# A change to a kernel

A Trainium2 kernel in raw Bass. Each change is traced through the code before it is run; then its result is given, and at the end why.

## The inputs

The reference program's inputs, by name, type and shape:

~~~text
x: float32 [16, 256, 512]
ctx_2048: float32 [16, 256, 512]
L0_attn_Wq: float32 [512, 512]
L0_attn_bq: float32 [512]
L0_attn_Wk: float32 [512, 512]
L0_attn_bk: float32 [512]
L0_attn_Wv: float32 [512, 512]
L0_attn_bv: float32 [512]
L0_attn_Wo: float32 [512, 512]
L0_attn_bo: float32 [512]
L0_attn_slopes: float32 [16]
L0_xattn_ssm_kernel: float32 [32, 512]
L0_xattn_D: float32 [32]
L0_ffn_router_gate: float32 [8, 512]
L0_ffn_expert_gate_up: float32 [8, 512, 512]
L0_ffn_expert_down: float32 [8, 256, 512]
~~~

## The kernel

This version passes the check below. Parts that the changes do not touch are left out, as marked.

~~~python
from contextlib import ExitStack
import concourse.bass as bass
from concourse import mybir
F32 = mybir.dt.float32
F32R = mybir.dt.float32r
BF16 = mybir.dt.bfloat16
I32 = mybir.dt.int32
U32 = mybir.dt.uint32
ALU = mybir.AluOpType
ACT = mybir.ActivationFunctionType
AX_X = mybir.AxisListType.X
P = 128
EPS = 1e-5
ds = bass.ds
# ... lines 15 to 17 left out
def wait_apart(engine, semaphore, value, passed):
    engine.wait_ge(semaphore, value)
    engine.sem_inc(passed, 1)
def reciprocal_sqrt(pool, out, variance, var_eps, scratch, step, count, done, passed):
    pool.tensor_scalar(var_eps, variance, EPS, None, ALU.add).then_inc(step, 1)
    wait_apart(pool, step, count + 1, passed)
    pool.tensor_scalar(out.bitcast(I32), var_eps.bitcast(I32), -0.5, RSQRT_MAGIC, ALU.mult, ALU.add).then_inc(step, 1)
    n = 2
    for i in range(NEWTON_STEPS):
        wait_apart(pool, step, count + n, passed)
        pool.tensor_tensor(scratch, var_eps, out, ALU.mult).then_inc(step, 1)
        wait_apart(pool, step, count + (n + 1), passed)
        pool.tensor_tensor(scratch, scratch, out, ALU.mult).then_inc(step, 1)
        wait_apart(pool, step, count + (n + 2), passed)
        pool.tensor_scalar(scratch, scratch, -0.5, 1.5, ALU.mult, ALU.add).then_inc(step, 1)
        wait_apart(pool, step, count + (n + 3), passed)
        last = pool.tensor_tensor(out, out, scratch, ALU.mult)
# ... lines 35 to 38 left out
def build_decoder(nc, x, ctx_t, wq_t, bq, wk_t, bk, wv_t, bv, wo_t, bo, slopes,
                  ssm_kernel, ssm_d, router_t, gate_up, down, out):
    B, T, E = x.shape
# ... lines 42 to 44 left out
    EC = E // P
# ... lines 46 to 48 left out
    SH = ssm_kernel.shape[0]
    SD = T // SH
    NE = router_t.shape[1]
    FI = down.shape[1]
    assert TT == 2 and EC == 4 and HPC == 4 and H == 16 and SD == 8 and B % 2 == 0
    x_tiles = x.rearrange("b (t p) e -> p (b t) e", p=P)
    out_tiles = out.rearrange("b (t p) e -> p (b t) e", p=P)
    with ExitStack() as whole:
        def sem(name):
            return whole.enter_context(nc.semaphore(name))
        def sbuf(name, shape, dt=F32, scope=whole):
            return scope.enter_context(nc.sbuf_tensor(name, shape, dt))
        def psum(name, shape, scope):
            return scope.enter_context(nc.psum_tensor(name, shape, F32))
        passed = sem("passed")
# ... lines 64 to 69 left out
        GB = B // 2
        GT = GB * TT
# ... lines 72 to 75 left out
        with ExitStack() as later:
            ctx_g = sbuf("ctx_g", [P, EC, GB * T], scope=later)
            x_res = sbuf("x_res", [P, NT, E], scope=later)
        x1_load = [sem(f"x1_load{g}") for g in range(2)]
        ctx_load = sem("ctx_load")
# ... lines 81 to 84 left out
        kernel_pad = nc.dram_tensor("kernel_pad", [SH, P + E], F32)
# ... lines 86 to 90 left out
        TABLE_ROWS = NE * N_TOK + NE * P
        row_table = nc.dram_tensor("row_table", [TABLE_ROWS, PAIR_ROW], F32)
        xn_rows = nc.dram_tensor("xn_rows", [N_TOK, E], F32)
        with ExitStack() as scope:
            def sb(name, shape, dt=F32):
                return sbuf(name, shape, dt, scope)
# ... lines 97 to 118 left out
            kernel_row = sb("kernel_row", [SH, P + E])
            d_col = sb("d_col", [SH, 1])
# ... lines 121 to 209 left out
            def is_first(k, par, h=0):
                return isinstance(k, int) and k == 0 and par == 0 and h < 2
            def steps(eng, emit):
                emit(0, 0, False, True, True)
                emit(0, 1, True, True, True)
                with eng.Fori(1, B // 2 - 1) as k:
# ... lines 216 to 221 left out
            def _(sp):
                def load_x(k, par):
                    b = batch(k, par)
                    if not (isinstance(k, int) and k == 0):
                        sp.wait_ge(xn_ready, b * TT - TT)
                        sp.wait_ge(bias_added, b * TT - TT)
                    sp.dma_start(x_in[par][:], x_tiles[:, ds(b * TT, TT), :]).then_inc(x_load[par], 16)
                def store_x1(k, par):
                    b = batch(k, par)
                    sp.wait_ge(x1_ready, b * TT + TT)
                    sp.dma_start(x1_tiles[:, ds(b * TT, TT), :], x_mid[par][:]).then_inc(x1_stored[par], 16)
# ... lines 233 to 251 left out
                def stack(k, par, r, q_part):
# ... lines 253 to 255 left out
                    to, parts = (q_stack, (q_hi, q_lo, q_hi)) if q_part else (k_stack, (k_hi, k_hi, k_lo))
                    for n, part in enumerate(parts):
                        sp.dma_start(to[n * DH:n * DH + DH, r, :, :].bitcast(F32),
# ... lines 259 to 279 left out
                for par in range(2):
                    sp.wait_ge(x1_stored[par], GB // 2 * 16)
                sp.wait_ge(free_rows_store, 16)
                sp.dma_start(ctx_g[:], ctx_view[:, :, 0:GB * T]).then_inc(ctx_load, 16)
# ... lines 284 to 290 left out
            def _(pool):
# ... lines 292 to 304 left out
                def add_output_bias(k, par):
# ... lines 306 to 308 left out
                    if not (isinstance(k, int) and k == 0):
                        wait_apart(pool, x1_stored[par], k * 16, passed)
                        wait_apart(pool, x1_stats, b * TT - TT, passed)
                    for tt in range(TT):
                        pool.tensor_tensor(x_mid[par][:, tt, :], x_in[par][:, tt, :], bo_row[:], ALU.add)\
# ... lines 314 to 316 left out
                def widen_inverses(k, par):
# ... lines 318 to 321 left out
                    for tt in range(TT):
                        last = pool.tensor_copy(inv_wide[:, tt, :].rearrange("p (h d) -> p h d", d=DH),
                                                inv_sum[:, tt, :].unsqueeze(2).to_broadcast([P, H, DH]))
# ... lines 325 to 335 left out
                pool.wait_ge(x1_moments, GB)
# ... lines 337 to 339 left out
            def _(pe):
# ... lines 341 to 353 left out
                def q_or_k(k, par, half, c, w, done, inverses_read):
# ... lines 355 to 359 left out
                    elif c == 0:
# ... lines 361 to 369 left out
                def token_rows(rows, w, tt, piece):
                    for e in (2 * piece, 2 * piece + 1):
                        for x_part, w_part in PARTS:
                            last = pe.matmul(ps_proj[:, tt, :], rows[x_part][:, e, tt * P:tt * P + P], w[w_part][:, e, :],
# ... lines 374 to 384 left out
                def spread_inverses(k, par, used_by):
                    pe.wait_ge(inv_wide_ready, batch(k, par) + 1)
                    for half in range(2):
                        if used_by == "x":
                            pe.wait_ge(xt_kept, batch(k, par) * 4 + (2 * 4 + 2 * half + 2))
                        elif used_by == "v":
# ... lines 391 to 442 left out
                def step(k, par, has_before, has_after, has_after_next):
                    b, prev, nxt = batch(k, par), before(k, par), after(k, par)
                    for h in range(H):
                        if h + 2 < H:
                            scores(k, par, h + 2)
                        elif has_after:
# ... lines 449 to 465 left out
                        elif h == 0 and has_before:
# ... lines 467 to 481 left out
                spread_inverses(B // 2 - 1, 1, "rows")
# ... lines 483 to 485 left out
            def _(dve):
# ... lines 487 to 494 left out
                def normalise(k, par, tt):
                    dve.wait_ge(rstd_ready, batch(k, par) + 1)
                    dve.tensor_scalar(xn[:, tt, :], x_in[par][:, tt, :], moments[:, tt, 0:1], rstd[:, tt:tt + 1],
                                      ALU.subtract, ALU.mult).then_inc(xn_ready, 1)
# ... lines 499 to 504 left out
                def keep_q_lo(k, par, half):
                    n = batch(k, par) * (2 * EC) + half * 4
                    for c in range(2):
                        f = 2 * half + c
                        dve.wait_ge(q_kept, n + (2 + c))
                        dve.scalar_tensor_tensor(q_lo[:, f, :], ps_proj[:, half, c * T:c * T + T], bq_col[:, f:f + 1],
                                                 q_hi[:, f, :], ALU.add, ALU.subtract).then_inc(q_kept, 1)
                def keep_k_lo(k, par, half):
                    n = batch(k, par) * (2 * EC) + half * 4
                    for c in range(2):
                        f = 2 * half + c
                        dve.wait_ge(k_kept, n + (2 + c))
                        dve.scalar_tensor_tensor(k_lo[:, f, :], ps_proj[:, half, c * T:c * T + T], bk_col[:, f:f + 1],
                                                 k_hi[:, f, :], ALU.add, ALU.subtract).then_inc(k_kept, 1)
                def head_alibi(k, par, h):
                    if not is_first(k, par, h):
                        dve.wait_ge(max_ready, head(k, par, h) - 1)
                    dve.tensor_scalar(alibi[h % 2][:], dist_neg[:], slope_scaled[:, HEADS[h]:HEADS[h] + 1], None,
                                      ALU.mult).then_inc(alibi_ready, 1)
                def score_max(k, par, h):
# ... lines 525 to 529 left out
                    for tt in range(TT):
                        last = dve.tensor_tensor_reduce(neg_scores[h % 2][:, tt, :], ps_scores[h % 2][:, tt, :],
                                                        alibi[h % 2][:, P - P * tt:P - P * tt + T], -Q_SCALE, 3e38,
                                                        ALU.add, ALU.min, neg_max[par][:, h, tt:tt + 1])
# ... lines 534 to 544 left out
                def normalise_o(k, par):
                    b = batch(k, par)
                    for half in range(2):
                        dve.wait_ge(pv_ready, b * HPC + 2 * half + 2)
                        dve.wait_ge(inv_kept, b * 2 + (half + 1))
                        dve.tensor_tensor(o_norm[:, 2 * half:2 * half + 2, :], ps_o[:, 2 * half:2 * half + 2, :],
                                          inv_b[:, 2 * half:2 * half + 2, :], ALU.mult).then_inc(o_kept, 1)
                def keep_o_lo(k, par):
                    for r in range(HPC):
                        dve.wait_ge(o_hi_kept, batch(k, par) * HPC + (r + 1))
                        dve.scalar_tensor_tensor(o_t[1][:, r, :], o_norm[:, r, :], bv_col[:, r:r + 1], o_t[0][:, r, :],
                                                 ALU.add, ALU.subtract).then_inc(o_lo_kept, 1)
                def add_attention(k, par, tt):
# ... lines 558 to 560 left out
                    dve.tensor_tensor(x_mid[par][:, tt, :], ps_proj[:, tt, :], x_mid[par][:, tt, :],
                                      ALU.add).then_inc(x1_ready, 1)
                def x1_statistics(k, par, tt):
# ... lines 564 to 572 left out
                    dve.tensor_copy(all_moments[:, ds(b * TT, TT), :], x1_moments_of[:]).then_inc(x1_moments, 1)
                def step(k, par, has_before, has_after, has_after_next):
                    prev, nxt = before(k, par), after(k, par)
                    for h in range(H):
                        if h + 1 < H:
                            score_max(k, par, h + 1)
                        elif has_after:
# ... lines 580 to 582 left out
                        elif has_after:
# ... lines 584 to 632 left out
                dve.tensor_scalar(dist_neg[:], dist[:], -1.0, None, ALU.mult).then_inc(alibi_step, 1)
                dve.wait_ge(alibi_step, 2)
                dve.tensor_tensor(dist_neg[:], dist_neg[:], dist[:], ALU.min).then_inc(alibi_step, 1)
                dve.tensor_scalar(slope_scaled[:], slope_row[:], 1 / Q_SCALE, None, ALU.mult).then_inc(alibi_step, 1)
                dve.tensor_tensor(kernel_row[:, P:P + 1], kernel_row[:, P:P + 1], d_col[:],
                                  ALU.add).then_inc(kernel_ready, 2)
# ... lines 639 to 662 left out
            def _(act):
                def keep_t_hi(k, par):
                    for half in range(2):
# ... lines 666 to 668 left out
                        act.activation(xn_t[0][:, 2 * half:2 * half + 2, :], ps_proj[:, half, :], ACT.Copy)\
                            .then_inc(xt_kept, 1)
                def keep_v(k, par, tt):
                    act.wait_ge(v_done, batch(k, par) * TT + (tt + 1))
                    act.activation(v[par][:, tt, :], ps_proj[:, tt, :], ACT.Copy).then_inc(v_kept, 1)
# ... lines 674 to 705 left out
                def keep_probs_t(k, par, h):
# ... lines 707 to 710 left out
                    act.activation(probs_t[h % (2 * HPC)][:], ps_probs_t[h % 2][:], ACT.Copy).then_inc(probs_t_kept[h % 2], 1)
                def keep_inverses(k, par):
                    for half in range(2):
                        act.wait_ge(inv_spread, batch(k, par) * 2 + (half + 1))
                        act.activation(inv_b[:, 2 * half:2 * half + 2, :], ps_proj[:, half, :], ACT.Copy)\
# ... lines 716 to 721 left out
                def step(k, par, has_before, has_after, has_after_next):
                    prev, nxt = before(k, par), after(k, par)
                    for h in range(H):
                        if h == 0 and has_before and H - 1 not in VECTOR_HEADS:
                            keep_probs_t(*prev, H - 1)
                        if h and h - 1 not in VECTOR_HEADS:
                            keep_probs_t(k, par, h - 1)
                        if h + 1 < H:
                            exponentials(k, par, h + 1)
                        elif has_after:
                            exponentials(*nxt, 0)
                        if has_before and h == SPREAD_SLOT:
                            keep_inverses(*prev)
                        if has_before and h == NORM_SLOT:
                            keep_o_hi(*prev)
                        if has_after and h == 0:
                            keep_t_hi(*nxt)
                        for half in range(2):
                            if has_after and h == V_SLOTS[2 * half + 1]:
                                keep_v(*nxt, half)
                            if has_after and h == Q_SLOTS[2 * half + 1]:
                                keep_q_hi(*nxt, half)
                            if has_after and h == K_SLOTS[2 * half + 1]:
                                keep_k_hi(*nxt, half)
                for dst, src in ((bq_col, bq), (bk_col, bk)):
                    act.dma_start(dst[:], src).then_inc(small_load, 16)
                for dst, src in ((bo_row, bo), (slope_row, slopes)):
                    act.dma_start(dst[:], src.partition_broadcast(P)).then_inc(small_load, 16)
                by_quad = bv.rearrange("(c r d) -> c d r", c=EC, r=HPC)
                for c in range(EC):
                    act.dma_start(bv_col[c * DH:c * DH + DH, :], by_quad[c], allow_slow_non_contiguous=True)\
                        .then_inc(small_load, 16)
                act.dma_start(d_col[:], ssm_d.rearrange("(h o) -> h o", o=1)).then_inc(small_load, 16)
                act.dma_start(kernel_row[:, P:], ssm_kernel).then_inc(small_load, 16)
                halves = [(w, half) for w in (wq, wk, wv, wo) for half in range(2)]
                def split_hi(n):
                    w, half = halves[n]
                    act.wait_ge(w_load[n % WEIGHT_BUFS], n // WEIGHT_BUFS * 16 + (EC * 16 if w is wo else 16))
                    act.activation(w[0][:, 2 * half:2 * half + 2, :], w_in[n % WEIGHT_BUFS][:], ACT.Copy)\
                        .then_inc(w_hi_ready, 1)
                split_hi(0)
                split_hi(1)
                keep_t_hi(0, 0)
                split_hi(2)
                split_hi(3)
                act.wait_ge(small_load, 16 * SMALL_LOADS)
                for half in range(2):
                    keep_q_hi(0, 0, half)
                split_hi(4)
                split_hi(5)
                for half in range(2):
                    keep_k_hi(0, 0, half)
                for tt in range(TT):
                    keep_v(0, 0, tt)
                split_hi(6)
                split_hi(7)
                exponentials(0, 0, 0)
                act.wait_ge(w_ready, 8)
                act.wait_ge(free_rows_store, 16)
                act.wait_ge(alibi_step, 4)
                steps(act, step)
                if H - 1 not in VECTOR_HEADS:
                    keep_probs_t(B // 2 - 1, 1, H - 1)
                keep_inverses(B // 2 - 1, 1)
# ... lines 786 to 797 stand in the diff
            sbuf("ctx_g_place", [P, EC, GB * T])
            sbuf("x_res_place", [P, NT, E])
# ... lines 800 to 806 stand in the diff
            c_rstd_step = sem("c_rstd_step")
            c_rstd = sem("c_rstd")
            c_xn = sem("c_xn")
            c_xt_done = sem("c_xt_done")
# ... lines 811 to 817 stand in the diff
            x2_ready = sem("x2_ready")
            x2_stats = sem("x2_stats")
            x2_moments = sem("x2_moments")
# ... lines 821 to 832 stand in the diff
            def _(sp):
                for g in range(2):
                    if g:
                        sp.wait_ge(pairs_ready, SH)
                        sp.dma_start(ctx_g[:], ctx_view[:, :, GB * T:]).then_inc(ctx_load, 16)
                    with sp.Fori(0, SH // TAP_BUFS) as k:
                        for r in range(TAP_BUFS):
                            sp.wait_ge(y_ready, k * TAP_BUFS + (g * SH + r + 1 - TAP_BUFS + Y_START))
                            sp.dma_start(taps[r][:], skewed[ds(k * TAP_BUFS + r, 1), :, :].rearrange("o p c -> p (o c)"))\
# ... lines 842 to 858 stand in the diff
                        form_pairs(g, 0, par)
                    if g == 0:
                        reciprocal_sqrt(pool, all_rstd[:, GT:NT], all_moments[:, GT:NT, 1], var_eps[:, GT:NT],
                                        newton[:, GT:NT], c_rstd_step, 0, c_rstd, passed)
                    with pool.Fori(1, SH // 2) as k:
                        for par in range(2):
                            form_pairs(g, k, par)
                            fold(g, k - 1, par)
                    for par in range(2):
                        fold(g, SH // 2 - 1, par)
                pool.wait_ge(x2_moments, GT)
                reciprocal_sqrt(pool, all_rstd[:, 0:GT], all_moments[:, 0:GT, 1], var_eps[:, 0:GT],
                                newton[:, 0:GT], x2_rstd_step, 0, x2_rstd, passed)
            @block.tensor
            def _(pe):
                pe.sem_inc(y_ready, Y_START)
                pe.sem_inc(c_xt_done, XT_DONE_START)
                def x_transposes(g, k, par):
                    n = k * 2 + (par + g * GB)
                    pe.wait_ge(c_xn, n * TT + TT)
                    pe.wait_ge(c_xt_kept, n + (1 - 2 + XT_START))
                    for c in range(EC):
                        for tt in range(TT):
                            last = pe.transpose(ps_y[par][:, c, tt * P:tt * P + P], xn_g[par][:, tt, c * P:c * P + P],
                                                ident[:])
                    last.then_inc(c_xt_done, 1)
                def convolve(g, k, r):
                    h = k * TAP_BUFS + (r + g * SH)
# ... lines 887 to 897 stand in the diff
                    if g:
                        pe.wait_ge(x2_ready, GT + X2_START)
                    with pe.Fori(0, GB // 2) as k:
                        for par in range(2):
                            x_transposes(g, k, par)
                    pe.wait_ge(c_xt_kept, (g + 1) * GB + XT_START)
                    with pe.Fori(0, SH // TAP_BUFS) as k:
                        for r in range(TAP_BUFS):
                            convolve(g, k, r)
                    pe.wait_ge(z_ready, (g + 1) * SH + Z_START)
                    for t in range(GT):
                        bank = ps_y[t % 8 // EC][:, t % EC, :]
                        pe.wait_ge(x2_ready, g * GT + t + 1 - 8 + X2_START)
                        for c in range(EC):
                            last = pe.transpose(bank[:, c * P:c * P + P], q_g[:, c, t * P:t * P + P], ident[:])
                        last.then_inc(zt_done, 1)
# ... lines 914 to 920 stand in the diff
                            act.wait_ge(c_xt_done, n + 1 + XT_DONE_START)
                            if g:
                                act.wait_ge(zt_done, GT)
                            act.activation(q_g[:, :, ds(k * (2 * T) + par * T, T)], ps_y[par][:, :, 0:T], ACT.Copy)\
# ... lines 925 to 935 stand in the diff
                    n = k * 2 + (par + g * GB)
                    dve.wait_ge(c_xt_done, n + (1 - 2 + XT_DONE_START))
                    for tt in range(TT):
                        t = n * TT + tt
# ... lines 940 to 964 stand in the diff
                    if g:
                        dve.wait_ge(c_rstd, 1)
                    with dve.Fori(0, GB // 2) as k:
                        for par in range(2):
                            normalise(g, k, par)
                    if g:
                        dve.wait_ge(x2_ready, GT + X2_START)
                        for t in range(GT + 1):
                            if t < GT:
                                dve.bn_stats(all_stats[:, t, :], x_res[:, t, :]).then_inc(x2_stats, 1)
                            if t:
                                dve.wait_ge(x2_stats, t)
                                dve.bn_aggr(all_moments[:, t - 1, :], all_stats[:, t - 1, :]).then_inc(x2_moments, 1)
# ... lines 978 to 990 stand in the diff
                        dve.tensor_tensor(x_res[:, n, :], ps_y[t % 8 // EC][:, t % EC, :], x_res[:, n, :],
                                          ALU.add).then_inc(x2_ready, 1)
        BATCH = 4
        N_BATCHES = NT // BATCH
        ROUNDS = N_BATCHES // 2
        RING = 12
        BUFS = 4
        ROW_BUFS = 6
        AHEAD = 5
        ROUTE_OPS = 24
        assert NE == 8 and N_TILES % RING == 0 and N_BATCHES % 2 == 0 and ROUNDS >= 2 and RING % BUFS == RING % ROW_BUFS == 0
        with ExitStack() as scope:
            def sb(name, shape, dt=F32):
                return sbuf(name, shape, dt, scope)
            w_gu_lo = sb("w_gu_lo", [P, NE, EC, 2 * FI], F32R)
            w_gu = (w_gu_hi, w_gu_lo)
            w_router = sb("w_router", [P, EC, NE])
            tile_expert_i = sb("tile_expert_i", [P, N_TILES], I32)
            tile_row_i = sb("tile_row_i", [P, N_TILES], I32)
            tile_wait_i = sb("tile_wait_i", [P, N_TILES], I32)
            def sb_in(part, name, shape, dt=F32):
                return sbuf(name, shape, dt, part)
            with ExitStack() as routing:
                xn_c = [sb_in(routing, f"xn_c{i}", [P, E]) for i in range(2 * BATCH)]
                w_half = [sb_in(routing, f"w_half{i}", [P, 2, 2 * FI]) for i in range(2)]
                xt_c = [sb_in(routing, f"xt_c{i}", [P, EC, P]) for i in range(2)]
                backward_i = sb_in(routing, "backward_i", [P, NE], I32)
                backward = sb_in(routing, "backward", [P, NE])
                first_row_i = sb_in(routing, "first_row_i", [P, NE], I32)
                first_row = sb_in(routing, "first_row", [P, NE])
                pair_i = sb_in(routing, "pair_i", [P, NT, TOP, 2], I32)
                pair = sb_in(routing, "pair", [P, NT, TOP, 2])
                ones_b = sb_in(routing, "ones_b", [P, P], BF16)
                before_b = sb_in(routing, "before_b", [P, P], BF16)
                best = [sb_in(routing, f"best{i}", [P, BATCH]) for i in range(TOP)]
                is_best = sb_in(routing, "is_best", [P, BATCH, NE])
                rest = sb_in(routing, "rest", [P, BATCH, NE])
                which = sb_in(routing, "which", [P, BATCH])
                one_hot = sb_in(routing, "one_hot", [P, BATCH, TOP, NE])
                chosen_b = sb_in(routing, "chosen_b", [P, BATCH, NE], BF16)
                ratio = [sb_in(routing, f"ratio{i}", [P, BATCH]) for i in range(2)]
                ratio_sum = sb_in(routing, "ratio_sum", [P, BATCH])
                place = sb_in(routing, "place", [P, BATCH, NE])
                place_of = sb_in(routing, "place_of", [P, BATCH, TOP, NE])
                position = sb_in(routing, "position", [P, BATCH, TOP])
                batch_sum = sb_in(routing, "batch_sum", [P, NE])
                lane_sum = sb_in(routing, "lane_sum", [P, NE])
                lane_sum_b = sb_in(routing, "lane_sum_b", [P, NE], BF16)
                pair_rows = [sb_in(routing, f"pair_rows{i}", [P, BATCH, TOP, PAIR_ROW]) for i in range(2)]
                dest = [sb_in(routing, f"dest{i}", [P, BATCH, TOP], U32) for i in range(2)]
                tiles_i = sb_in(routing, "tiles_i", [P, NE], I32)
                tiles_f = sb_in(routing, "tiles_f", [P, NE])
                tile_end = sb_in(routing, "tile_end", [P, NE])
                ones_f = sb_in(routing, "ones_f", [P, NE])
                tile_iota_i = sb_in(routing, "tile_iota_i", [P, N_TILES], I32)
                tile_iota = sb_in(routing, "tile_iota", [P, N_TILES])
                turn_i = sb_in(routing, "turn_i", [P, N_TILES], I32)
                turn_f = sb_in(routing, "turn_f", [P, N_TILES])
                new_expert = sb_in(routing, "new_expert", [P, N_TILES])
                tile_past = sb_in(routing, "tile_past", [P, N_TILES, NE])
                tile_expert = sb_in(routing, "tile_expert", [P, N_TILES])
                tile_start = sb_in(routing, "tile_start", [P, N_TILES])
# ... lines 1053 to 1109 left out
            y_ready = sem("y_row_ready")
            y_scattered = [sem(f"y_scattered{i}") for i in range(BUFS)]
            x2_stored = sem("x2_stored")
            NT_START, ST_LO_START, HIDDEN_START, DOWN_START, Y_START, KEPT_START = 2, 2, 2, 2, 2, 1
# ... lines 1114 to 1117 left out
            def row(tile, t):
                return tile[:, ds(t, 1), :].rearrange("p o e -> p (o e)")
            def first_round(k):
                return isinstance(k, int) and k == 0
            def rounds(eng, n, per_round, emit):
                for k in (0, None, n - 1):
                    if k is None and n == 2:
                        pass
                    elif k is None:
                        with eng.Fori(1, n - 1) as k:
# ... lines 1128 to 1148 left out
            def split_lo(eng, half, e):
                lo, hi = [w[:, ds(e, 1), 2 * half:2 * half + 2, :].rearrange("p o c f -> p (o c) f")
# ... lines 1151 to 1158 left out
            def _(sp):
# ... lines 1160 to 1177 left out
                def load_pairs(kk, r, last):
                    n = tile_no(kk, r)
                    if not first_round(kk):
                        wait_apart(sp, y_ready, n + 1 - RING + Y_START, passed)
                        wait_apart(sp, pair_load[r], kk * 16, passed)
                    first = sp.value_load(tile_row_i[0:1, ds(n, 1)], min_val=0, max_val=TABLE_ROWS - P)
                    sp.dma_start(pair_row[r][:], row_table[ds(first, P), :]).then_inc(pair_load[r], 16)
# ... lines 1185 to 1188 left out
            def _(pool):
# ... lines 1190 to 1210 left out
                def scatter_pairs(k, par, last):
                    wait_apart(pool, pair_rows_ready, batch_no(k, par) + 1, passed)
                    for i in range(BATCH):
                        for s in range(TOP):
                            pool.indirect_dma_start(
                                out=row_table[:, :], out_offset=bass.IndirectOffsetOnAxis(ap=dest[par][:, i, s:s + 1], axis=0),
# ... lines 1217 to 1227 left out
                def gather(kk, r):
# ... lines 1229 to 1232 left out
                    pool.indirect_dma_start(
                        out=srow[r % ROW_BUFS][:], out_offset=None, in_=xn_rows[:, :],
                        in_offset=bass.IndirectOffsetOnAxis(ap=take[r][:, 0:1], axis=0), bounds_check=N_TOK - 1,
                        oob_is_err=False).then_inc(row_load[r % ROW_BUFS], 16)
                def tile_step(kk, r, last):
# ... lines 1238 to 1240 left out
                    if one_back:
                        landed = pool.value_load(tile_wait_i[0:1, ds(tile_no(kk, r) - 1, 1)], min_val=16,
                                                 max_val=N_TILES // BUFS * 16)
                    wait_apart(pool, y_ready, tile_no(kk, r) + 1 + Y_START, passed)
# ... lines 1245 to 1248 left out
                    elif r:
                        wait_apart(pool, y_scattered[r - 1], 16, passed)
                    pool.indirect_dma_start(
                        out=out_rows, out_offset=bass.IndirectOffsetOnAxis(ap=back[r][:, 0:1], axis=0),
                        in_=y_row[r % BUFS][:], in_offset=None, bounds_check=N_TOK - 1,
                        oob_is_err=False, compute_op=ALU.add).then_inc(y_scattered[r % BUFS], 16)
# ... lines 1255 to 1262 left out
            def _(pe):
                pe.sem_inc(down_done, DOWN_START)
# ... lines 1265 to 1282 left out
                def rank(k, par):
# ... lines 1284 to 1288 left out
                    pe.matmul(ps_rank[:, 0:cols], ones_b[:], lane_sum_b[:].unsqueeze(1).to_broadcast([P, BATCH, NE]),
                              start=False, stop=True).then_inc(ranked, 1)
                def route_step(k, par, last):
                    for i in range(BATCH):
                        if i + 1 < BATCH:
                            n_transposes(k, par, i + 1)
                        elif not last:
# ... lines 1296 to 1314 left out
                def expert(kk, r):
                    return pe.value_load(tile_expert_i[0:1, ds(tile_no(kk, r), 1)], min_val=0, max_val=NE - 1)
                def gate_and_up(kk, r, e):
# ... lines 1318 to 1320 left out
                    for c in range(EC):
                        for x_part, w_part in ((0, 0), (0, 1), (1, 0)):
                            last = pe.matmul(ps_gu[:, r % 2, :], st[r % 2][x_part][:, c, :],
                                             w_gu[w_part][:, ds(e, 1), c, :].rearrange("p o f -> p (o f)"),
                                             start=(c == 0 and w_part == x_part == 0), stop=(c == EC - 1 and x_part == 1))
                    last.then_inc(gu_done, 1)
                def h_transposes(kk, r):
                    n = tile_no(kk, r)
                    pe.wait_ge(hidden_ready, n + 1 + HIDDEN_START)
                    pe.wait_ge(ht_kept, n + KEPT_START)
# ... lines 1331 to 1333 left out
                def down_rows(kk, r, e):
                    n = tile_no(kk, r)
                    pe.wait_ge(ht_kept, n + 1 + KEPT_START)
                    pe.wait_ge(y_ready, n + 1 - 2 + Y_START)
                    for c in range(FC):
                        last = pe.matmul(ps_down[:, r % 2, :], hidden_t[r % 2][:, c, :],
                                         w_down[:, ds(e, 1), c, :].rearrange("p o f -> p (o f)"),
# ... lines 1341 to 1361 left out
            def _(act):
                act.sem_inc(nt_kept, NT_START)
                act.sem_inc(y_ready, Y_START)
                def split_hi(e):
                    act.wait_ge(x2_stored, e * 16 + 16)
                    for half in range(2):
                        act.wait_ge(w_half_load[half], e * 16 + 16)
                        act.activation(w_gu_hi[:, ds(e, 1), 2 * half:2 * half + 2, :].rearrange("p o c f -> p (o c) f"),
                                       w_half[half][:], ACT.Copy).then_inc(w_gu_hi_ready, 1)
# ... lines 1371 to 1373 left out
                def route_step(k, par, last):
                    for i in range(BATCH):
# ... lines 1376 to 1380 left out
                        act.dma_start(xn_view[:, ds(t, 1), :], xn_c[buf][:].unsqueeze(1)).then_inc(n_stored[buf], 16)
                        act.wait_ge(nt_done, t + 1)
                        act.activation(xt_c[i % 2][:], ps_x[:, i % 2, :], ACT.Copy).then_inc(nt_kept, 1)
# ... lines 1384 to 1392 left out
                def keep_st(kk, r):
                    act.wait_ge(st_done, tile_no(kk, r) + 1)
                    act.activation(st[r % 2][0][:], ps_x[:, r % 2, :], ACT.Copy).then_inc(st_hi_kept, 1)
# ... lines 1396 to 1400 left out
                def weigh(kk, r):
# ... lines 1402 to 1405 left out
                    act.activation(y_row[r % BUFS][:], ps_down[:, r % 2, :], ACT.Copy,
                                   scale=pair_row[r][:, SCORE:SCORE + 1]).then_inc(y_ready, 1)
# ... lines 1408 to 1418 left out
            def _(dve):
                dve.sem_inc(hidden_ready, HIDDEN_START)
                dve.sem_inc(ht_kept, KEPT_START)
                dve.sem_inc(st_lo_kept, ST_LO_START)
                def n_rows(k, par):
                    for i in range(BATCH):
# ... lines 1425 to 1429 left out
                        dve.tensor_scalar(xn_c[buf][:], row(x_res, t), all_moments[:, ds(t, 1), 0], all_rstd[:, ds(t, 1)],
                                          ALU.subtract, ALU.mult).then_inc(n_ready, 1)
                def route_batch(k, par):
# ... lines 1433 to 1438 left out
                    def by_token(tile):
                        return tile[:].unsqueeze(2).to_broadcast([P, BATCH, NE])
                    logit = ps_logit[par][:, 0:BATCH * NE].rearrange("p (t n) -> p t n", n=NE)
                    numbers = backward[:].unsqueeze(1).to_broadcast([P, BATCH, NE])
                    wait_apart(dve, logits_done, b + 1, passed)
                    for s, values in enumerate((logit, rest[:])):
                        chain(dve.tensor_reduce(best[s][:], values, AX_X, ALU.max))
                        chain(dve.tensor_tensor(is_best[:], values, by_token(best[s]), ALU.is_equal))
                        chain(dve.tensor_tensor(is_best[:], is_best[:], numbers, ALU.mult))
                        chain(dve.tensor_reduce(which[:], is_best[:], AX_X, ALU.max))
                        chain(dve.tensor_tensor(one_hot[:, :, s, :], numbers, by_token(which), ALU.is_equal))
                        if s == 0:
                            chain(dve.scalar_tensor_tensor(rest[:], one_hot[:, :, 0, :], -3.0e38, logit, ALU.mult, ALU.add))
                            dve.sem_inc(logits_read, 1)
                    dve.tensor_tensor(chosen_b[:], one_hot[:, :, 0, :], one_hot[:, :, 1, :], ALU.add).then_inc(chosen_ready, 1)
# ... lines 1454 to 1462 left out
                    run(dve.tensor_copy(pair_rows[par][:, :, :, 0:2], pair[:, ds(b * BATCH, BATCH), :, :]))
                    wait_apart(dve, ratio_ready, b + 1, passed)
                    added = run(dve.tensor_scalar(ratio_sum[:], ratio[par][:], 1.0, None, ALU.add))
                    wait_apart(dve, ranked, b + 1, passed)
                    placed = run(dve.tensor_tensor(place[:], ps_rank[:, 0:BATCH * NE].rearrange("p (t n) -> p t n", n=NE),
                                                   first_row[:].unsqueeze(1).to_broadcast([P, BATCH, NE]), ALU.add))
# ... lines 1469 to 1471 left out
                    for s in range(TOP):
                        picked = run(dve.tensor_tensor(place_of[:, :, s, :], place[:], one_hot[:, :, s, :], ALU.mult))
                    need(first_score)
                    run(dve.tensor_tensor(pair_rows[par][:, :, 1, SCORE], ratio[par][:], pair_rows[par][:, :, 0, SCORE],
                                          ALU.mult))
                    need(picked)
                    positioned = run(dve.tensor_reduce(position[:], place_of[:], AX_X, ALU.add))
                    in_batch = run(dve.tensor_reduce(batch_sum[:], chosen_b[:].rearrange("p t n -> p n t"), AX_X, ALU.add))
# ... lines 1480 to 1482 left out
                    in_all = run(dve.tensor_tensor(lane_sum[:], lane_sum[:], batch_sum[:], ALU.add))
                    need(destined)
                    dve.sem_inc(pair_rows_ready, 1)
                    need(in_all)
                    need(run(dve.tensor_copy(lane_sum_b[:], lane_sum[:])))
                    dve.sem_inc(summed, 1)
                    assert steps[0] <= ROUTE_OPS
                    dve.sem_inc(route, ROUTE_OPS - steps[0])
# ... lines 1491 to 1507 left out
                for n, (to, of) in enumerate(((backward, backward_i), (first_row, first_row_i), (pair, pair_i),
                                              (tile_iota, tile_iota_i), (turn_f, turn_i))):
                    dve.tensor_copy(to[:], of[:]).then_inc(const_step, 1)
# ... lines 1511 to 1519 left out
                chain(dve.tensor_scalar(tiles_i[:], ps_count[:, 0:NE], float(P - 1), None, ALU.add))
                chain(dve.tensor_scalar(tiles_i[:], tiles_i[:], 7, None, ALU.arith_shift_right))
                chain(dve.tensor_copy(tiles_f[:], tiles_i[:]))
                chain(dve.tensor_tensor_scan(tile_end[:], ones_f[:], tiles_f[:], 0.0, ALU.mult, ALU.add))
                chain(dve.tensor_tensor(tile_past[:], tile_iota[:].unsqueeze(2).to_broadcast([P, N_TILES, NE]),
                                        tile_end[:].unsqueeze(1).to_broadcast([P, N_TILES, NE]), ALU.is_ge))
                chain(dve.tensor_reduce(tile_expert[:], tile_past[:], AX_X, ALU.add))
                chain(dve.tensor_tensor(tile_past[:], tile_past[:], tiles_f[:].unsqueeze(1).to_broadcast([P, N_TILES, NE]),
                                        ALU.mult))
                chain(dve.tensor_reduce(tile_start[:], tile_past[:], AX_X, ALU.add))
                chain(dve.tensor_tensor(tile_iota[:], tile_iota[:], tile_start[:], ALU.subtract))
                chain(dve.tensor_scalar(tile_iota[:], tile_iota[:], float(P), None, ALU.mult))
                chain(dve.scalar_tensor_tensor(tile_start[:], tile_expert[:], float(N_TOK), tile_iota[:], ALU.mult, ALU.add))
# ... lines 1533 to 1537 left out
                dve.scalar_tensor_tensor(tile_wait_i[:, 0:N_TILES - 1], new_expert[:, 0:N_TILES - 1], 16.0,
                                         turn_f[:, 0:N_TILES - 1], ALU.mult, ALU.add).then_inc(tiles_known, 1)
# ... lines 1540 to 1553 left out
                def gated(kk, r):
                    dve.wait_ge(silu_ready, tile_no(kk, r) + 1)
                    dve.tensor_tensor(hidden[r % 2][:], ps_gu[:, r % 2, FI:2 * FI], silu_g[r % 2][:], ALU.mult)\
# ... lines 1557 to 1575 left out
def kernel(x, ctx_2048, L0_attn_Wq, L0_attn_bq, L0_attn_Wk, L0_attn_bk, L0_attn_Wv, L0_attn_bv,
# ... lines 1577 to 1581 left out
    B, T, E = x.shape
# ... lines 1583 to 1606 left out
~~~

## The check

Each version is built for the chip and then run in the instruction-level simulator with its race detector on. The run must end, and the outputs must be finite and agree with the reference within bounds. A version can fail by a data race, a semaphore race, a deadlock, NaN or inf, wrong values, a read of memory that it has not written, or a refusal by the build. The simulator fills memory that was never written with NaN and refuses most reads of bytes that still belong to an earlier tile. The race detector takes semaphore waits and drains, with what follows from them, as order. Queue order serves between TensorE's matmuls and transposes, except in the row-tile case below; on another engine it does not order a compute instruction's write after an earlier compute instruction's read, whatever the distance. It also counts as data races, when nothing orders them, two engines on one PSUM bank and 32-partition quadrant, reads included; two matmuls from different row tiles of one tiling mode into one bank and quadrant; and two Pool instructions in which different Q7 cores both read or both write the same 16 partitions, the cores being counted from each operand's start partition. A wait on an engine's compute instruction covers its earlier compute instructions. Most reads of SBUF or PSUM bytes last written under another tensor's name are refused, padding included.

## Change 1, to the kernel above

~~~diff
--- before.py
+++ after.py
@@ -786,12 +786,9 @@
                 keep_o_hi(B // 2 - 1, 1)
         PAIRS = SD * (SD + 1) // 2
         TAP_BUFS = 4
-        FOLD = 2
-        def pair_segments():
-            segments = [(0, 0, 0, SD)]
-            for d in range(1, SD // 2):
-                segments += [(d * SD, 0, d, SD - d), (d * SD + SD - d, SD - d, 0, d)]
-            return segments + [(SD // 2 * SD, 0, SD // 2, SD // 2)]
+        HALF = SD // 2
+        ROW = SD + HALF - 1
+        ROWS = HALF * ROW + SD
         with ExitStack() as scope:
             def sb(name, shape, dt=F32):
                 return sbuf(name, shape, dt, scope)
@@ -800,7 +797,10 @@
             q_g = sb("q_g", [P, EC, GB * T])
             taps = [sb(f"taps{i}", [P, E]) for i in range(TAP_BUFS)]
             pairs = [sb(f"pairs{i}", [P, EC, GB, PAIRS]) for i in range(2)]
-            prods = [sb(f"prods{i}", [P, EC, GB, SD, SD]) for i in range(2)]
+            prods = [sb(f"prods{i}", [P, EC * GB, SD, SD]) for i in range(2)]
+            y_rows = [sb(f"y_rows{i}", [P, EC * GB, ROWS]) for i in range(2)]
+            q_ring = [sb(f"q_ring{i}", [P, EC * GB, 2 * SD]) for i in range(2)]
+            ctx_ring = [sb(f"ctx_ring{i}", [P, EC * GB, 2 * SD]) for i in range(2)]
             xn_g = [sb(f"xn_g{i}", [P, TT, E]) for i in range(2)]
             ps_y = [psum(f"ps_y{i}", [P, EC, E], scope) for i in range(2)]
             tap_load = [sem(f"tap_load{i}") for i in range(TAP_BUFS)]
@@ -811,7 +811,10 @@
             c_xt_kept = sem("c_xt_kept")
             pairs_ready = sem("pairs_ready")
             y_ready = sem("y_ready")
+            ctx_ring_ready = sem("ctx_ring_ready")
+            y_kept = sem("y_kept")
             prods_ready = sem("prods_ready")
+            halved = sem("halved")
             folded = sem("folded")
             z_ready = sem("z_ready")
             zt_done = sem("zt_done")
@@ -821,12 +824,19 @@
             x2_rstd_step = sem("x2_rstd_step")
             x2_rstd = sem("x2_rstd")
             Y_START, PRODS_START, XT_START, X2_START = TAP_BUFS, 2, 2, 8
-            Z_START, XT_DONE_START = 2, 2
+            Z_START, XT_DONE_START, KEPT_START = 2, 2, 2
             def by_head(tile):
                 return tile[:, :, :].rearrange("p m (b s i) -> p m b s i", b=GB, s=SH)
             def head_of(tile, h, i, n):
                 v = by_head(tile)[:, :, :, ds(h, 1), i:i + n]
                 return v.rearrange("p m b s i -> p m b (s i)")
+            def by_lane(tile, h):
+                v = tile[:, :, :].rearrange("p m (b s i) -> p (m b) s i", b=GB, s=SH)[:, :, ds(h, 1), :]
+                return v.rearrange("p n s i -> p n (s i)")
+            def turned(tile, n):
+                return bass.AP(tensor=tile, offset=0, ap=[[EC * GB * 2 * SD, P], [2 * SD, EC * GB], [1, n], [1, SD]])
+            def main_rows(tile, n):
+                return bass.AP(tensor=tile, offset=0, ap=[[EC * GB * ROWS, P], [ROWS, EC * GB], [ROW, n], [1, SD]])
             skewed = bass.AP(tensor=kernel_pad, offset=1, ap=[[P + E, SH], [1, P], [1, E]])
             block = scope.enter_context(nc.Block())
             @block.sync
@@ -842,17 +852,25 @@
                                 .then_inc(tap_load[r], 16)
             @block.gpsimd
             def _(pool):
+                pool.sem_inc(z_ready, Z_START)
                 def form_pairs(g, k, par):
                     pool.wait_ge(y_ready, k * 2 + (g * SH + par + 1 - 2 + Y_START))
-                    for col, i, j, n in pair_segments():
-                        last = pool.tensor_tensor(pairs[par][:, :, :, col:col + n],
-                                                  head_of(ctx_g, k * 2 + par, i, n),
-                                                  head_of(ctx_g, k * 2 + par, j, n), ALU.mult)
-                    last.then_inc(pairs_ready, 1)
+                    wait_apart(pool, ctx_ring_ready, k * 2 + (g * SH + par + 1), passed)
+                    own = by_lane(ctx_g, k * 2 + par)
+                    to = pairs[par][:, :, :, :].rearrange("p m b q -> p (m b) q")
+                    pool.tensor_tensor(to[:, :, 0:HALF * SD].rearrange("p n (d i) -> p n d i", i=SD),
+                                       own.unsqueeze(2).to_broadcast([P, EC * GB, HALF, SD]),
+                                       turned(ctx_ring[par], HALF), ALU.mult)
+                    pool.tensor_tensor(to[:, :, HALF * SD:PAIRS], own[:, :, 0:HALF], own[:, :, HALF:SD], ALU.mult)\
+                        .then_inc(pairs_ready, 1)
                 def fold(g, k, par):
-                    wait_apart(pool, prods_ready, k * 2 + (g * SH + par + 1 + PRODS_START), passed)
-                    first = prods[par][:, :, :, :, 0:FOLD]
-                    pool.tensor_tensor(first, first, prods[par][:, :, :, :, SD - FOLD:SD], ALU.add).then_inc(folded, 1)
+                    h = k * 2 + (g * SH + par)
+                    wait_apart(pool, halved, h + 1, passed)
+                    pool.tensor_tensor(prods[par][:, :, 0:2, :], prods[par][:, :, 0:2, :], prods[par][:, :, 2:4, :], ALU.add)\
+                        .then_inc(folded, 1)
+                    wait_apart(pool, folded, h + 1, passed)
+                    pool.tensor_tensor(by_lane(q_g, k * 2 + par), prods[par][:, :, 0, :], prods[par][:, :, 1, :], ALU.add)\
+                        .then_inc(z_ready, 1)
                 for g in range(2):
                     pool.wait_ge(ctx_load, 16 * g + 16)
                     for par in range(2):
@@ -887,11 +905,12 @@
                     par = r % 2
                     pe.wait_ge(pairs_ready, h + 1)
                     pe.wait_ge(tap_load[r], k * 16 + (g * (SH // TAP_BUFS) * 16 + 16))
-                    pe.wait_ge(prods_ready, h + (1 - 2 + PRODS_START))
+                    pe.wait_ge(y_kept, h + (1 - 2 + KEPT_START))
                     for lc in range(EC):
                         for mc in range(lc + 1):
                             block_cols = (lc - mc) * P
-                            last = pe.matmul(ps_y[par][:, lc, 0:GB * PAIRS], taps[r][:, block_cols:block_cols + P],
+                            last = pe.matmul(ps_y[par][:, lc, :].rearrange("p (b q) -> p b q", b=GB)[:, :, 0:PAIRS],
+                                             taps[r][:, block_cols:block_cols + P],
                                              pairs[par][:, mc, :, :], start=(mc == 0), stop=(mc == lc))
                     last.then_inc(y_ready, 1)
                 for g in range(2):
@@ -914,7 +933,34 @@
             @block.scalar
             def _(act):
                 act.sem_inc(c_xt_kept, XT_START)
+                act.sem_inc(y_kept, KEPT_START)
+                def ring_of(to, tile, h):
+                    return act.activation(to[:].rearrange("p n (u i) -> p n u i", u=2),
+                                          by_lane(tile, h).unsqueeze(2).to_broadcast([P, EC * GB, 2, SD]), ACT.Copy)
+                def turn_ctx(g, k, par):
+                    if not (isinstance(k, int) and k == 0):
+                        act.wait_ge(pairs_ready, k * 2 + (g * SH + par - 1))
+                    elif g:
+                        act.wait_ge(pairs_ready, SH)
+                    ring_of(ctx_ring[par], ctx_g, k * 2 + par).then_inc(ctx_ring_ready, 1)
+                def keep_y(g, k, par):
+                    h = k * 2 + (par + g * SH)
+                    act.wait_ge(prods_ready, h + (1 - 2 + PRODS_START))
+                    ring_of(q_ring[par], q_g, k * 2 + par)
+                    act.wait_ge(y_ready, h + (1 + Y_START))
+                    y = ps_y[par][:].rearrange("p c (b q) -> p (c b) q", b=GB)
+                    near = y[:, :, 0:HALF * SD].rearrange("p n (d i) -> p n d i", i=SD)
+                    rows = y_rows[par]
+                    whole_rows = rows[:, :, 0:HALF * ROW].rearrange("p n (d r) -> p n d r", r=ROW)
+                    act.activation(whole_rows[:, :, :, 0:SD], near, ACT.Copy)
+                    act.activation(whole_rows[:, :, 0:HALF - 1, SD:ROW], near[:, :, 1:HALF, SD - HALF + 1:SD], ACT.Copy)
+                    act.activation(rows[:, :, HALF * ROW:ROWS].rearrange("p n (u i) -> p n u i", u=2),
+                                   y[:, :, HALF * SD:PAIRS].unsqueeze(2).to_broadcast([P, EC * GB, 2, HALF]),
+                                   ACT.Copy).then_inc(y_kept, 1)
                 for g in range(2):
+                    act.wait_ge(ctx_load, 16 * g + 16)
+                    for par in range(2):
+                        turn_ctx(g, 0, par)
                     with act.Fori(0, GB // 2) as k:
                         for par in range(2):
                             n = k * 2 + (par + g * GB)
@@ -925,11 +971,17 @@
                                 .then_inc(c_xt_kept, 1)
                     if g == 0:
                         act.dma_start(x_res[:, GT:NT, :], x1_tiles[:, GT:NT, :]).then_inc(x1_load[1], 16)
+                    act.wait_ge(c_xt_kept, (g + 1) * GB + XT_START)
+                    with act.Fori(0, SH // 2 - 1) as k:
+                        for par in range(2):
+                            keep_y(g, k, par)
+                            turn_ctx(g, k + 1, par)
+                    for par in range(2):
+                        keep_y(g, SH // 2 - 1, par)
             @block.vector
             def _(dve):
                 dve.sem_inc(prods_ready, PRODS_START)
                 dve.sem_inc(x2_ready, X2_START)
-                dve.sem_inc(z_ready, Z_START)
                 def row(tile, t):
                     return tile[:, ds(t, 1), :].rearrange("p o e -> p (o e)")
                 def normalise(g, k, par):
@@ -940,25 +992,21 @@
                         dve.tensor_scalar(xn_g[par][:, tt, :], row(x_res, t), all_moments[:, ds(t, 1), 0], all_rstd[:, ds(t, 1)],
                                           ALU.subtract, ALU.mult).then_inc(c_xn, 1)
                 def multiply(g, k, par):
-                    h, own = k * 2 + (par + g * SH), k * 2 + par
-                    dve.wait_ge(y_ready, h + (1 + Y_START))
+                    h = k * 2 + (par + g * SH)
+                    dve.wait_ge(y_kept, h + (1 + KEPT_START))
                     dve.wait_ge(z_ready, h + (1 - 2 + Z_START))
-                    y = ps_y[par][:, :, 0:GB * PAIRS].rearrange("p c (b q) -> p c b q", b=GB)
-                    for col, i, j, n in pair_segments():
-                        d = col // SD
-                        uses = [(i, j, d)]
-                        if d == SD // 2:
-                            uses += [(j, i, d)]
-                        elif d:
-                            uses += [(j, i, SD // 2 + d)]
-                        for to, q_from, term in uses:
-                            last = dve.tensor_tensor(prods[par][:, :, :, to:to + n, term], y[:, :, :, col:col + n],
-                                                     head_of(q_g, own, q_from, n), ALU.mult)
+                    dve.tensor_tensor(prods[par][:, :, 0:HALF + 1, :], main_rows(y_rows[par], HALF + 1),
+                                      turned(q_ring[par], HALF + 1), ALU.mult)
+                    for e in range(HALF + 1, SD):
+                        d = SD - e
+                        last = dve.tensor_tensor(prods[par][:, :, e, :], y_rows[par][:, :, d * ROW - d:d * ROW - d + SD],
+                                                 q_ring[par][:, :, e:e + SD], ALU.mult)
                     last.then_inc(prods_ready, 1)
-                def add_up(g, k, par):
-                    wait_apart(dve, folded, k * 2 + (par + g * SH + 1), passed)
-                    dve.tensor_reduce(head_of(q_g, k * 2 + par, 0, SD), prods[par][:, :, :, :, 0:SD - FOLD], AX_X,
-                                      ALU.add).then_inc(z_ready, 1)
+                def halve(g, k, par):
+                    h = k * 2 + (par + g * SH)
+                    wait_apart(dve, prods_ready, h + (1 + PRODS_START), passed)
+                    dve.tensor_tensor(prods[par][:, :, 0:HALF, :], prods[par][:, :, 0:HALF, :], prods[par][:, :, HALF:SD, :],
+                                      ALU.add).then_inc(halved, 1)
                 dve.wait_ge(x1_rstd, 1)
                 for g in range(2):
                     dve.wait_ge(x1_load[g], 16)
@@ -978,13 +1026,13 @@
                     dve.wait_ge(c_xt_kept, (g + 1) * GB + XT_START)
                     multiply(g, 0, 0)
                     multiply(g, 0, 1)
-                    add_up(g, 0, 0)
+                    halve(g, 0, 0)
                     with dve.Fori(1, SH // 2) as k:
                         multiply(g, k, 0)
-                        add_up(g, k - 1, 1)
+                        halve(g, k - 1, 1)
                         multiply(g, k, 1)
-                        add_up(g, k, 0)
-                    add_up(g, SH // 2 - 1, 1)
+                        halve(g, k, 0)
+                    halve(g, SH // 2 - 1, 1)
                     for t in range(GT):
                         n = g * GT + t
                         dve.wait_ge(zt_done, n + 1)
~~~

### Trace

1. Hunks in order.
- Constants: `FOLD` and `pair_segments` go; HALF = 4, ROW = 11, ROWS = 52.
- Buffers: `prods` becomes [P, EC*GB, 8, 8]; `y_rows`, `q_ring` and `ctx_ring` are new, two each.
- Semaphores: `ctx_ring_ready`, `y_kept` and `halved` are new; `KEPT_START` = 2.
- Views `by_lane`, `turned` and `main_rows` are added.
- Pool: `z_ready` start, `form_pairs` in two operations, `fold` in two, the second writing `q_g`.
- PE: `convolve` waits on `y_kept` and writes each b at a stride of E/GB.
- ACT: `turn_ctx`, `keep_y` and their loops.
- DVE: `multiply` in four operations; `halve` replaces `add_up`.

2. Sizes. The probable figures are E = 512, T = 256 and SH = 32. The omitted call gives B; GB = 8 fits both 8*36 = 288 ≤ 512 and a split of 512 by GB. With GB = 8 the block holds ctx_g 32 KiB, x_res 64, q_g 32, taps 8, pairs 9, prods 16, y_rows 13, rings 4 + 4, xn_g 8, about 190 KiB. About 208 KiB are usable. The outer tensors are partly left out, so the complete total cannot be formed; the printed part leaves about 18 KiB.

3. Are the pairs in the same columns as before? `turned(ctx_ring[par], HALF)` reads ring[d+i], highest index 3+7 = 10 of 16, where ring[u] = c[u mod 8]. Column 8d+i is thus c[i]*c[(i+d) mod 8]. The old segments gave c[i]*c[i+d] and, from column 8d+8-d, c[8-d..]*c[0..], which is the same. Columns 32 to 35 are c[i]*c[i+4]. The match is exact.

4. Are all read bytes of `y_rows` written? Row d starts at 11d; elements 0..7 are y_d, and 8..10 are y_{d+1}[5:8] for d = 0, 1, 2. Elements 41..43 stay unwritten. `main_rows(…, 5)` reads 0..7, 11..18, 22..29, 33..40 and 44..51; the last is y_4 written twice. For e = 5, d = 3 it reads 30..37: 30..32 are y_3[5:8] and 33..37 are y_3[0:5]. For e = 6 it reads 20..27: y_2[6:8], y_2[0:6]. For e = 7 it reads 10..17: y_1[7], y_1[0:7]. None touches 41..43.

5. Do the products add up correctly? For e ≤ 4 the term is y_e[i]*q[(i+e) mod 8], with row 4 as y_4[i mod 4]. For e > 4 it is y_d[(i-d) mod 8]*q[(i+e) mod 8], and i+e is i-d mod 8. Those are the eight partners of i, each once. `q_ring[par][:, :, e:e + SD]` ends at 15 of 16. Halving 8→4, 4→2, 2→1 sums all eight, each in place at matching positions.

6. Operand legality. The Trainium skill's page on DVE scalar operands, raw-bit mode and state calls the tensor-tensor layout one of three 3-D patterns. The widest new operand has free dims [32, 4 or 5, 8], which is three. The partition steps 512 and 1664 equal the tensors' rows of 32*16 and 32*52 elements, and no later dim steps a partition. Pool touches only SBUF. ACT reads `ps_y` and writes fp32 to SBUF. The matmul output for one lc spans 7*64+36 = 484 columns, inside one bank; `start=(mc == 0)` clears only bank lc. Unwritten gap columns 36..63 are never read.

7. PSUM reuse. Conv h waits `y_kept` ≥ h+1; the start of 2 plus h-1 increments means keep_y(h-2) is finished, and the increment on ACT's last activation covers the earlier two PSUM reads. ACT reads after `y_ready` ≥ h+5, conv h complete. DVE no longer reads `ps_y` in `multiply`, so ACT and DVE do not meet there. The zt transposes wait `z_ready` ≥ 34; z of h = 31 follows halve, multiply and keep_y(31). Their banks are free.

8. Ring buffers. keep_y(h) waits `prods_ready` ≥ h+1, that is multiply(h-2) finished, before writing `q_ring` and `y_rows`. For h = 32 it is 33, multiply(30). turn_ctx(h) waits `pairs_ready` ≥ h-1, form(h-2). In the first trip, k+1 = 1, par 0, the value is 1: pairs 0. The last trip k = 14 reaches head 31, inside the tensor. At g = 1 the two initial turns wait 32. Pool then waits `ctx_ring_ready` ≥ h+1. All reads are ordered.

9. Can the DMA for group 1 overwrite `ctx_g` while ACT still reads it? SP waits `pairs_ready` ≥ 32. Each form follows its turn through `ctx_ring_ready`, so all 32 ACT reads precede. ACT itself waits `ctx_load` ≥ 32 before turning group 1.

10. `prods` and `q_g`. multiply(h) waits `z_ready` ≥ h+1: the start 2 plus h-1, so Pool's final read for h-2 is over. halve waits `prods_ready` ≥ h+3, its own multiply. The first fold waits `halved` ≥ h+1; the second waits `folded` ≥ h+1, which its own first operation raises, so the Pool read after write is ordered. Pool then overwrites head h of `q_g`; ACT's ring read of that head preceded `y_kept` h, on which multiply waited. In group 1 ACT writes `q_g` only after `zt_done` ≥ GT, and PE transposed only after all Pool writes.

11. Deadlock, group 0. ACT: turns 0, 1, transposes' copies, keep 0, turn 2, keep 1, turn 3. Pool: forms 0, 1, then form 2, fold 0, form 3, fold 1. Form 2 needs conv 0 and turn 2, hence keep 0, which needs conv 0 only. DVE: multiply 0, 1, halve 0, multiply 2 (needs z 0), halve 1, multiply 3 (z 1), halve 2. Fold 0 stands behind form 2, which needs nothing from multiply 2. In a middle trip form h+2 needs keep h, then multiply h-2, then z h-4, whose fold stands earlier on Pool. At the end, folds 30 and 31 need only halves 30 and 31. No cycle forms.

12. Group border. ACT after keep 31 waits `pairs_ready` 32 and the load; SP reaches that load after its tap loop. Pool's form 32 waits `y_ready` ≥ 35, conv 30, then turn 32. DVE goes to the x2 additions, which need zt only. All are reachable.

13. Semaphores. `z_ready` has its start and every increment on Pool now, and DVE's old start is removed. `y_kept`, `halved` and `ctx_ring_ready` each have one incrementing engine. No new wait can be met by a foreign increment.

14. Weighing. No fault was found. The riskiest new access is Pool's write to `q_g` against ACT's `ring_of(q_ring[par], q_g, …)`; `dve.wait_ge(y_kept, h + (1 + KEPT_START))` together with the `halved` wait closes it. What remains is the unseen SBUF total and names in the omitted lines. The forecast is that the version passes.

Verdict before the run: it passes the check (chance of passing: 86 in 100).

### Result

The version passed the check. It also gave the right result on a Trainium2 chip.

## Why change 1 passed

A near version failed with a data race:

~~~text
RaceCondition: Single-core race (core 0)
READ(q_g) without proper synchronization with prior op WRITE(q_g) which is Activation instruction #1035, but this READ is only synchronized with Activation instructions through #1034.
Prior Instruction I-6745 : ACT Activation out=[dt.float32@q_g_set:R[Activation_tmp_6743][[8192, 128], [2048, 4], [1, 256]]] in=[dt.float32@ps_y0_set:[[2048, 128], [512, 4], [1, 256]], 0, 1, 0] func=ActivationFunctionType.Copy  update:S[c_xt_kept]++1
[cut]
~~~

From that version to this one:

~~~diff
--- before.py
+++ after.py
@@ -972,4 +972,5 @@
                     if g == 0:
                         act.dma_start(x_res[:, GT:NT, :], x1_tiles[:, GT:NT, :]).then_inc(x1_load[1], 16)
+                    act.wait_ge(c_xt_kept, (g + 1) * GB + XT_START)
                     with act.Fori(0, SH // 2 - 1) as k:
                         for par in range(2):
~~~

The weak place is ACT reading its own output. In each group ACT copies the transposed `ps_y` into `q_g` with `ACT.Copy`, each copy incrementing `c_xt_kept`. `keep_y` then waits on `prods_ready` and runs `ring_of(q_ring[par], q_g, k * 2 + par)`. That read stands before `act.wait_ge(y_ready, ...)`. For h = 0 its preceding wait needs `prods_ready` ≥ 1, which the start value 2 already meets.

The near version differs only by lacking `act.wait_ge(c_xt_kept, (g + 1) * GB + XT_START)`. Its message names `q_g`, the write as Activation instruction #1035 (I-6745, from `ps_y0_set`, updating `c_xt_kept`), and a read synchronized only through #1034. The reader is not named. The one differing line is a wait on ACT, and PE's reads of `q_g` already follow PE's own wait on `c_xt_kept`, so the reader is ACT's `ring_of` on `q_g`.

The printed pattern [8192, 128], [2048, 4] gives GB * T = 2048, so GB = 8 with T = 256. The wait is then for 10 in group 0 and 18 in group 1: the start 2 plus every copy so far.

The deciding rule is in the message. The Trainium skill's VectorE page ("The DRAIN you can't avoid") supports it for two consecutive instructions: without a semaphore wait or an explicit drain between them, a same-engine read after write is unsafe, and a ScalarE accumulator output used as the next `scale` operand was measured stale. Whether this particular copy would read stale on a chip was not run.

The trace in hindsight. The forecast was right, but the trace never tested the pair that the near version lost. Step 10 decided for it, ordering Pool's and PE's uses of `q_g` without ACT's read of ACT's own copies. Step 1 also leaves the added `c_xt_kept` wait out of the ACT hunks.

Step 11 is incomplete in "keep 0, which needs conv 0 only": ACT must also pass `c_xt_kept` ≥ 10 before keep 0. PE passes the same wait before conv 0, and this closes no cycle, since all eight copies stand earlier on ACT.

Step 5 is false in "each in place": the last halving, 2→1, writes `q_g`, as step 1 says; the sum is still right.

Step 14 calls the Pool write against ACT's ring read the riskiest access; that pair is ordered as stated, yet the near run failed on ACT's write and a later read of `q_g`.

Step 2 guessed sizes; the message supports GB = 8 and T = 256. The pass settles its open SBUF total.

To carry over. When a change makes ACT read a buffer that ACT itself filled in an earlier loop, look for a wait on the fill's own completion semaphore before the first read, and check that start values do not already satisfy the other waits.
